# A change to a kernel

A Trainium2 kernel in raw Bass. Each change is traced through the code before it is run; then its result is given, and at the end why.

## The inputs

The reference program's inputs, by name, type and shape:

~~~text
dense_ctx: float32 [2048, 16]
ids: int32 [2048, 16]
tbl_0: float32 [1000, 256]
tbl_1: float32 [1000, 256]
tbl_2: float32 [1250, 256]
tbl_3: float32 [12500, 256]
tbl_4: float32 [1000, 256]
tbl_5: float32 [1250, 256]
tbl_6: float32 [1250, 256]
tbl_7: float32 [1000, 256]
tbl_8: float32 [1000, 256]
tbl_9: float32 [12500, 256]
tbl_10: float32 [1000, 256]
tbl_11: float32 [1000, 256]
tbl_12: float32 [12500, 256]
tbl_13: float32 [12500, 256]
tbl_14: float32 [12500, 256]
tbl_15: float32 [1000, 256]
W_top1: float32 [64, 512]
b_top1: float32 [512]
W_top2: float32 [512, 256]
b_top2: float32 [256]
W_top3: float32 [256, 1]
L0_rec_Ws: float32 [3, 16, 256]
L0_rec_bs: float32 [3, 16]
~~~

## The kernel

This version passes the check below.

~~~python
import concourse.bass as bass
from concourse import mybir
from contextlib import ExitStack
B, F, E, L, O = 2048, 16, 256, 3, 16
DENSE, H1, H2 = 16, 512, 256
P = 128
NB = B // P
NC = E // P
FB = 4
NK = F // FB
COLS = F * P
BANK = FB * P
PIECE = FB * BANK
ROWS = 2 * O
FF = F * F
LAST = NB - 1
PAIRS = [(f, g, c) for f, g in ((0, 1), (0, 2), (1, 2), (0, 3), (1, 3), (2, 3)) for c in range(NC)]
NP = len(PAIRS)
RING = 4
HALF = O // 2
NZ = 4
LAYER_AFTER = (2, 3, 8, 10)
BY_SCALAR = 6
NIN = L * O + DENSE
QUARTER = O // 4
SCALAR_SUMS = (8, 9)
GROUPS = ["A", "squares", "B", "inner", "C"]
NG = len(GROUPS)
RELUS = 2
CHUNKS = [(0, 4), (4, 3), (7, 3), (10, 3), (13, 2), (15, 1)]
NCHUNK = len(CHUNKS)
NJOBS = 8
TOP_SLOTS = (
    (None, (0, None), (1, None), (2, None), (3, None)),
    ((4, None), (5, (0, 1)), (5, (2, 3)), None, None),
    ((6, (0, 1)), (6, (2, 3)), None, (7, None), None),
)
TOP_SLOTS_LAST = (TOP_SLOTS[1][0], TOP_SLOTS[1][1], TOP_SLOTS[1][2], TOP_SLOTS[2][0], TOP_SLOTS[2][1])
WIDE = 4 * P
def block_order(t):
    return (0, 1, 2, 3) if t == 0 else (0, 2, 1, 3)
def turn(t, k, c):
    return NK * NC * t + NC * block_order(t).index(k) + c + 1
def pair(t, f, g, c):
    return NP * t + PAIRS.index((f, g, c)) + 1
def clipped(t, group):
    return NG * t + GROUPS.index(group) + 1
def top_slots(t):
    if t == LAST:
        return [(NCHUNK - 3, *job) for job in TOP_SLOTS_LAST]
    slots = [None] * 5
    for n, (first, tiles) in enumerate(CHUNKS[:-2]):
        at = t - (first + tiles + 1)
        if 0 <= at < len(TOP_SLOTS):
            slots = [(n, *job) if job else None for job in TOP_SLOTS[at]]
    return slots
def top_ends(t, slot):
    job = top_slots(t)[slot]
    return job and job[2] != (0, 1) and job[:2]
def tower(nc, tables, ids, dense, w0, wu, bias0, bias12, identity, pick0, w_top1, w_top2, w_top3, b_top1, b_top2,
          out):
    f32, i32, u32 = mybir.dt.float32, mybir.dt.int32, mybir.dt.uint32
    ALU = mybir.AluOpType
    ACT = mybir.ActivationFunctionType
    ctx = ExitStack()
    with ctx:
        def sb(name, shape, dt=f32):
            return ctx.enter_context(nc.sbuf_tensor(name, shape, dt))
        def sem(name):
            return ctx.enter_context(nc.semaphore(name))
        gathered = sb("gathered", [P, 2, F, E])
        xt = sb("xt", [P, 2, NC, COLS])
        squares = sb("squares", [P, NC, COLS])
        prods = sb("prods", [P, RING, PIECE])
        inner = sb("inner", [P, NC, NK, 2, 3 * P])
        relus = sb("relus", [P, RELUS, BANK])
        u_all = sb("u_all", [P, BANK])
        u_sb = sb("u_sb", [P, 2, L - 1, O, F])
        zprods = sb("zprods", [P, L - 1, O, F, F])
        zt = sb("zt", [P, NB, NIN])
        ztop = sb("ztop", [NIN, WIDE])
        idx = sb("idx", [P, NB * F], i32)
        w0_sb = sb("w0_sb", [P, 2, NC, ROWS])
        wu_sb = sb("wu_sb", [P, NC, ROWS])
        bias0_sb = sb("bias0_sb", [P, 1])
        bias0x2 = sb("bias0x2", [P, 1])
        bias12_sb = sb("bias12_sb", [P, 2 * O])
        ident = sb("ident", [P, P])
        pick0_sb = sb("pick0_sb", [P, O])
        wt1 = sb("wt1", [NIN, H1])
        wt2 = sb("wt2", [P, 4, H2])
        wt3 = sb("wt3", [P, 2, ROWS])
        bt1 = sb("bt1", [P, 4])
        bt2 = sb("bt2", [P, 2])
        h1 = sb("h1", [P, 4, WIDE])
        h2 = sb("h2", [P, 2, WIDE])
        y = sb("y", [1, WIDE])
        zero = sb("zero", [P, 1])
        ps = [ctx.enter_context(nc.psum_tensor(f"ps{i}", [P, BANK], f32)) for i in range(8)]
        ps_x, ps_pairs, ps_misc, ps_z = ps[0:4], ps[4], ps[5], ps[6:8]
        idx_loaded = sem("idx_loaded")
        ident_loaded = sem("ident_loaded")
        consts_loaded = sem("consts_loaded")
        top_loaded = sem("top_loaded")
        rows_loaded = [[sem(f"rows_loaded{r}{k}") for k in range(NK)] for r in range(2)]
        bias_ready = sem("bias_ready")
        block_done = sem("block_done")
        xt_ready = sem("xt_ready")
        pair_ready = sem("pair_ready")
        pair_done = sem("pair_done")
        first_inner_ready = sem("first_inner_ready")
        inner_ready = sem("inner_ready")
        inner_done = sem("inner_done")
        squares_ready = sem("squares_ready")
        squares_done = sem("squares_done")
        clip_ready = sem("clip_ready")
        added = sem("added")
        u_done = sem("u_done")
        u_kept = sem("u_kept")
        u_turned = sem("u_turned")
        u_ready = sem("u_ready")
        dense_loaded = sem("dense_loaded")
        zprods_ready = sem("zprods_ready")
        zsummed = sem("zsummed")
        z1_ready = sem("z1_ready")
        zscaled = sem("zscaled")
        zero_set = sem("zero_set")
        last_ready = sem("last_ready")
        scalar_summed = sem("scalar_summed")
        vector_summed = sem("vector_summed")
        vector_top = sem("vector_top")
        top_done = sem("top_done")
        top_ready = sem("top_ready")
        stored = sem("stored")
        block = ctx.enter_context(nc.Block())
        NCONST, NTOP = 5, 5
        def x_bank(k, c):
            return ps_x[c if k % 2 == 0 else NC + c]
        def top_bank(n, j):
            return (ps_misc, *ps_x, ps_misc, ps_pairs, ps_misc)[j] if n >= NCHUNK - 2 else ps_misc
        def columns(t, k, c):
            return xt[:, t % 2, c, BANK * k:BANK * (k + 1)]
        def over_g(ap):
            return ap.rearrange("p (f b) -> p f b", f=FB).unsqueeze(2).to_broadcast([P, FB, FB, P])
        def over_f(ap):
            return ap.rearrange("p (g b) -> p g b", g=FB).unsqueeze(1).to_broadcast([P, FB, FB, P])
        def piece(ap):
            return ap.rearrange("p (f g b) -> p f g b", f=FB, g=FB)
        def inner_product(engine, t, d, k0, k1):
            x = xt[:, t % 2, :, :].rearrange("p c (k n) -> p c k n", k=NK)[:, :, k0:k1, :]
            n = P * (FB - d)
            into = inner[:, :, k0:k1, min(d, 2) - 1, :]
            into = into[:, :, :, 2 * P:3 * P] if d == 3 else into[:, :, :, 0:n]
            return engine.tensor_tensor(into, x[:, :, :, 0:n], x[:, :, :, P * d:P * d + n], ALU.mult)
        @block.gpsimd
        def _(pool):
            pool.wait_ge(idx_loaded, 16)
            def gather(t, blocks):
                for k in blocks:
                    if t >= 2:
                        pool.wait_ge(block_done, turn(t - 2, k, NC - 1))
                    for f in range(FB * k, FB * (k + 1)):
                        pool.indirect_dma_start(
                            out=gathered[:, t % 2, f, :], out_offset=None, in_=tables[f],
                            in_offset=bass.IndirectOffsetOnAxis(ap=idx[:, F * t + f:F * t + f + 1].bitcast(u32),
                                                                axis=0),
                        ).then_inc(rows_loaded[t % 2][k], 16)
            def inner_products(t):
                pool.wait_ge(xt_ready, NK * NC * (t + 1))
                pool.wait_ge(inner_done, t)
                for d in range(1, FB):
                    inner_product(nc.gpsimd, t, d, 0, NK).then_inc(inner_ready, 1)
            gather(0, block_order(0))
            gather(1, block_order(1))
            for t in range(1, NB):
                ahead = 2 if t == 1 else 3
                if t + 1 < NB:
                    gather(t + 1, block_order(t + 1)[:ahead])
                inner_products(t)
                if t + 1 < NB:
                    gather(t + 1, block_order(t + 1)[ahead:])
        @block.sync
        def _(sp):
            sp.dma_start(idx[:], ids).then_inc(idx_loaded, 16)
            sp.dma_start(ident[:], identity).then_inc(ident_loaded, 16)
            for dst, src in ((w0_sb[:], w0), (wu_sb[:], wu), (bias0_sb[:], bias0), (bias12_sb[:], bias12),
                             (pick0_sb[:], pick0)):
                sp.dma_start(dst, src).then_inc(consts_loaded, 16)
            sp.wait_ge(block_done, NC * 2)
            sp.dma_start(zt[:, :, L * O:NIN], dense).then_inc(dense_loaded, 16)
            for dst, src in ((wt1[:], w_top1), (wt2[:], w_top2), (wt3[:], w_top3), (bt1[:], b_top1),
                             (bt2[:], b_top2)):
                sp.dma_start(dst, src).then_inc(top_loaded, 16)
            def store(n):
                first, tiles = CHUNKS[n]
                sp.wait_ge(top_ready, NJOBS * (n + 1) - (3 if n == NCHUNK - 1 else 0))
                sp.dma_start(out[first:first + tiles, :].rearrange("a p -> (a p)").unsqueeze(0),
                             y[:, 0:P * tiles]).then_inc(stored, 16)
            for n in range(NCHUNK):
                store(n)
            sp.wait_ge(stored, 16 * NCHUNK)
        @block.vector
        def _(dve):
            def product(t, n):
                f, g, c = PAIRS[n]
                dve.wait_ge(xt_ready, max(turn(t, f, c), turn(t, g, c)))
                if NP * t + n >= RING:
                    dve.wait_ge(pair_done, NP * t + n - RING + 1)
                nc.vector.tensor_tensor(piece(prods[:, (NP * t + n) % RING, :]), over_f(x_bank(g, c)[:, :]),
                                        over_g(columns(t, f, c)), ALU.mult).then_inc(pair_ready, 1)
            def layer_product(s, i):
                n = NZ * s + i
                layer, half = i // 2, i % 2
                if layer == 0:
                    dve.wait_ge(u_ready, s + 1)
                    dve.wait_ge(added, NG * (s + 1))
                else:
                    dve.wait_ge(z1_ready, s + 1)
                if s:
                    dve.wait_ge(zsummed, n - NZ + 1)
                gs = F - BY_SCALAR if layer else F
                z = ps_z[s % 2][:, O * layer:O * layer + gs]
                outputs = slice(HALF * half, HALF * (half + 1))
                u = u_sb[:, s % 2, layer, outputs, :]
                nc.vector.tensor_tensor(zprods[:, layer, outputs, 0:gs, :],
                                        z.unsqueeze(1).unsqueeze(3).to_broadcast([P, HALF, gs, F]),
                                        u.unsqueeze(2).to_broadcast([P, HALF, gs, F]),
                                        ALU.mult).then_inc(zprods_ready, 1)
            nc.vector.memset(zero[:], 0.0).then_inc(zero_set, 1)
            dve.wait_ge(zero_set, 1)
            dve.wait_ge(xt_ready, NC)
            for d in range(1, FB):
                inner_product(nc.vector, 0, d, 0, 1).then_inc(first_inner_ready, 1)
            for t in range(NB):
                for n in range(NP):
                    if t == 0 and n == 2 * NZ:
                        dve.wait_ge(xt_ready, NK * NC)
                        for d in range(1, FB):
                            inner_product(nc.vector, 0, d, 1, NK).then_inc(first_inner_ready, 1)
                    product(t, n)
                    if t and n in LAYER_AFTER:
                        layer_product(t - 1, LAYER_AFTER.index(n))
            def last_product(layer, q):
                z = zt[:, LAST, O:2 * O] if layer else ps_z[LAST % 2][:, 0:O]
                if q == 0 and layer == 0:
                    dve.wait_ge(u_ready, NB)
                    dve.wait_ge(added, NG * NB)
                if q == 0 and layer:
                    dve.wait_ge(scalar_summed, 1)
                    dve.wait_ge(vector_summed, 1)
                dve.wait_ge(zsummed, NZ * (LAST - 1) + 2 * layer + q // 2 + 1)
                outputs = slice(QUARTER * q, QUARTER * (q + 1))
                nc.vector.tensor_tensor(zprods[:, layer, outputs, :, :],
                                        z.unsqueeze(1).unsqueeze(3).to_broadcast([P, QUARTER, F, F]),
                                        u_sb[:, LAST % 2, layer, outputs, :].unsqueeze(2).to_broadcast(
                                            [P, QUARTER, F, F]), ALU.mult).then_inc(last_ready, 1)
            def last_sums(layer):
                dve.wait_ge(last_ready, 4 * (layer + 1))
                for o in range(SCALAR_SUMS[layer], O):
                    z = zprods[:, layer, o, :, :].rearrange("p g f -> p (g f)")
                    n = O * layer + o
                    last = nc.vector.scalar_tensor_tensor(z, z, bias12_sb[:, n:n + 1], zero[:].to_broadcast([P, FF]),
                                                          ALU.add, ALU.max, accum_out=zt[:, LAST, O + n:O + n + 1])
                last.then_inc(vector_summed, 1)
            def last_top(j):
                n = NCHUNK - 1
                dve.wait_ge(top_done, NJOBS * n + j + 1)
                into, bias = (h1[:, j - 1, 0:P], bt1[:, j - 1:j]) if j < 5 else (h2[:, j - 5, 0:P], bt2[:, j - 5:j - 4])
                nc.vector.tensor_scalar(into, top_bank(n, j)[:, 0:P], bias, 0.0, ALU.add,
                                        ALU.max).then_inc(vector_top, 1)
            for layer in range(L - 1):
                for q in range(4):
                    last_product(layer, q)
                last_sums(layer)
            for j in (2, 4, 6):
                last_top(j)
        @block.scalar
        def _(act):
            act.wait_ge(consts_loaded, 16 * NCONST)
            nc.scalar.activation(bias0x2[:], bias0_sb[:], ACT.Copy, scale=2.0).then_inc(bias_ready, 1)
            def evacuate(t, k, c):
                act.wait_ge(block_done, turn(t, k, c))
                if t >= 2 and k == 0 and c == 0:
                    act.wait_ge(pair_ready, NP * (t - 1))
                    act.wait_ge(inner_ready, (FB - 1) * (t - 2))
                if t >= 1 and k == 0 and c == 0:
                    act.wait_ge(u_done, t)
                nc.scalar.activation(columns(t, k, c), x_bank(k, c)[:, :], ACT.Copy).then_inc(xt_ready, 1)
            def square(t, c):
                if t and c == 0:
                    act.wait_ge(squares_done, t)
                act.wait_ge(xt_ready, turn(t, NK - 1, c))
                nc.scalar.activation(squares[:, c, :], xt[:, t % 2, c, :], ACT.Square).then_inc(squares_ready, 1)
            def clip(t, group):
                n = clipped(t, group) - 1
                if group == "squares":
                    act.wait_ge(squares_done, t + 1)
                elif group == "inner":
                    act.wait_ge(inner_done, t + 1)
                else:
                    act.wait_ge(pair_done, NP * t + 4 * ("ABC".index(group) + 1))
                if n >= RELUS:
                    act.wait_ge(added, n - RELUS + 1)
                width = {"squares": 2 * P, "inner": 3 * P}.get(group, BANK)
                bank = ps_misc if group in ("squares", "inner") else ps_pairs
                once = group == "squares"
                if n == 0:
                    act.wait_ge(bias_ready, 1)
                nc.scalar.activation(relus[:, n % RELUS, 0:width], bank[:, 0:width], ACT.Relu,
                                     bias=(bias0_sb if once else bias0x2)[:, 0:1],
                                     scale=1.0 if once else 2.0).then_inc(clip_ready, 1)
            def keep_u(s):
                act.wait_ge(u_done, s + 1)
                nc.scalar.activation(u_all[:, :], ps_misc[:, :], ACT.Copy).then_inc(u_kept, 1)
            def keep_turned_u(s):
                act.wait_ge(u_turned, s + 1)
                if s >= 2:
                    act.wait_ge(zprods_ready, NZ * (s - 1))
                for j in range(NK):
                    u = ps_misc[:, :].rearrange("p (i j l o) -> p j l o i", i=FB, j=NK, l=2)[:, j, :, :, :]
                    last = nc.scalar.activation(u_sb[:, s % 2, :, :, FB * j:FB * (j + 1)], u, ACT.Copy)
                last.then_inc(u_ready, 1)
            def layer_sum(s, i, start=0, stop=HALF):
                n = NZ * s + i
                layer, half = i // 2, i % 2
                if start == 0:
                    act.wait_ge(zprods_ready, n + 1)
                    if layer:
                        act.wait_ge(zscaled, s + 1)
                for m in range(start, stop):
                    o = O * layer + HALF * half + m
                    z = zprods[:, layer, HALF * half + m, :, :]
                    last = nc.scalar.activation(z, z, ACT.Relu, bias=bias12_sb[:, o:o + 1],
                                                accum_out=zt[:, s, O + o:O + o + 1])
                if stop == HALF:
                    last.then_inc(zsummed, 1)
            def keep_z(s):
                act.wait_ge(zsummed, NZ * s + 2)
                nc.scalar.activation(ps_z[s % 2][:, O:2 * O], zt[:, s, O:2 * O], ACT.Copy)
                nc.scalar.activation(zt[:, s, 0:O], ps_z[s % 2][:, 0:O], ACT.Copy).then_inc(z1_ready, 1)
            def scale_u(s):
                act.wait_ge(z1_ready, s + 1)
                for g in range(F - BY_SCALAR, F):
                    last = nc.scalar.activation(zprods[:, 1, :, g, :], u_sb[:, s % 2, 1, :, :], ACT.Copy,
                                                scale=zt[:, s, O + g:O + g + 1])
                last.then_inc(zscaled, 1)
            def top(n, j):
                act.wait_ge(top_done, NJOBS * n + j + 1)
                bank, width = top_bank(n, j), P * CHUNKS[n][1]
                if j == 0:
                    done = nc.scalar.activation(ztop[:, 0:width], bank[0:NIN, 0:width], ACT.Copy)
                elif j < 5:
                    done = nc.scalar.activation(h1[:, j - 1, 0:width], bank[:, 0:width], ACT.Relu,
                                                bias=bt1[:, j - 1:j])
                elif j < 7:
                    done = nc.scalar.activation(h2[:, j - 5, 0:width], bank[:, 0:width], ACT.Relu,
                                                bias=bt2[:, j - 5:j - 4])
                else:
                    if n:
                        act.wait_ge(stored, 16 * n)
                    done = nc.scalar.activation(y[0:1, 0:width], bank[0:1, 0:width], ACT.Copy)
                done.then_inc(top_ready, 1)
            def top_slot(t, slot):
                if top_ends(t, slot):
                    act.wait_ge(top_loaded, 16 * NTOP)
                    top(*top_ends(t, slot))
            for k in range(3):
                for c in range(NC):
                    evacuate(0, k, c)
            for t in range(NB):
                steps, more = t >= 1, t + 1 < NB
                if steps:
                    evacuate(t, 1, 1)
                    clip(t - 1, "C")
                if t >= 2:
                    layer_sum(t - 2, 3, 2, 4)
                evacuate(t, 3, 0)
                if t >= 2:
                    layer_sum(t - 2, 3, 4)
                evacuate(t, 3, 1)
                square(t, 0)
                keep_u(t)
                square(t, 1)
                keep_turned_u(t)
                if steps:
                    layer_sum(t - 1, 0, 0, 4)
                clip(t, "A")
                if steps:
                    layer_sum(t - 1, 0, 4)
                clip(t, "squares")
                if steps:
                    layer_sum(t - 1, 1, 0, 2)
                if more:
                    evacuate(t + 1, 0, 0)
                top_slot(t, 0)
                if steps:
                    layer_sum(t - 1, 1, 2, 5)
                if more:
                    evacuate(t + 1, 0, 1)
                top_slot(t, 1)
                if steps:
                    layer_sum(t - 1, 1, 5)
                    keep_z(t - 1)
                if more:
                    evacuate(t + 1, 2, 0)
                top_slot(t, 2)
                clip(t, "B")
                if more:
                    evacuate(t + 1, 2, 1)
                if steps:
                    scale_u(t - 1)
                clip(t, "inner")
                if steps:
                    layer_sum(t - 1, 2, 0, 4)
                top_slot(t, 3)
                if steps:
                    layer_sum(t - 1, 2, 4)
                top_slot(t, 4)
                if more:
                    evacuate(t + 1, 1, 0)
                if steps:
                    layer_sum(t - 1, 3, 0, 2)
            def last_sum(layer, o):
                if o % QUARTER == 0:
                    act.wait_ge(last_ready, 4 * layer + o // QUARTER + 1)
                n = O * layer + o
                z = zprods[:, layer, o, :, :]
                done = nc.scalar.activation(z, z, ACT.Relu, bias=bias12_sb[:, n:n + 1],
                                            accum_out=zt[:, LAST, O + n:O + n + 1])
                if o == SCALAR_SUMS[layer] - 1:
                    done.then_inc(scalar_summed, 1)
            clip(LAST, "C")
            layer_sum(LAST - 1, 3, 2)
            top(NCHUNK - 3, NJOBS - 1)
            for layer in range(L - 1):
                for o in range(SCALAR_SUMS[layer]):
                    if o % 2 == 0 and o < 2 * 4:
                        top(NCHUNK - 2, 4 * layer + o // 2)
                    last_sum(layer, o)
                if layer == 0:
                    act.wait_ge(last_ready, 4)
                    nc.scalar.activation(zt[:, LAST, 0:O], ps_z[LAST % 2][:, 0:O], ACT.Copy)
            for j in (0, 1, 3, 5, 7):
                top(NCHUNK - 1, j)
        @block.tensor
        def _(pe):
            pe.wait_ge(ident_loaded, 16)
            def transposes(t, k, c):
                r = t % 2
                pe.wait_ge(rows_loaded[r][k], 16 * FB * (t // 2 + 1))
                if k == 2:
                    pe.wait_ge(xt_ready, turn(t, 0, c))
                elif k == 3:
                    pe.wait_ge(pair_ready, pair(t, 0, 1, c))
                elif t:
                    pe.wait_ge(pair_ready, pair(t - 1, k + 1, k + 2, c))
                for i in range(FB):
                    last = nc.tensor.transpose(x_bank(k, c)[:, P * i:P * (i + 1)],
                                               gathered[:, r, FB * k + i, P * c:P * (c + 1)], ident[:])
                last.then_inc(block_done, 1)
            def misc_free(t, what):
                if what == "u":
                    if t:
                        pe.wait_ge(clip_ready, clipped(t - 1, "inner"))
                    for slot in (3, 4):
                        if t and top_ends(t - 1, slot):
                            n, j = top_ends(t - 1, slot)
                            pe.wait_ge(top_ready, NJOBS * n + j + 1)
                elif what == "squares":
                    pe.wait_ge(u_ready, t + 1)
                else:
                    pe.wait_ge(clip_ready, clipped(t, "squares"))
            def contract(t, n):
                part, group = n // 2 % 2, n // 4
                c = n % NC
                pe.wait_ge(pair_ready, NP * t + n + 1)
                if n % 4 == 0 and (t or group):
                    pe.wait_ge(clip_ready, clipped(t, "ABC"[group - 1]) if group else clipped(t - 1, "C"))
                for q in range(FB):
                    last = nc.tensor.matmul(ps_pairs[ROWS * q:ROWS * (q + 1), :], w0_sb[:, part, c, :],
                                            prods[:, (NP * t + n) % RING, BANK * q:BANK * (q + 1)],
                                            start=(part == c == 0), stop=(part == 1 and c == NC - 1))
                last.then_inc(pair_done, 1)
            def contract_squares(t):
                misc_free(t, "squares")
                for c in range(NC):
                    pe.wait_ge(squares_ready, NC * t + c + 1)
                    for part in range(2):
                        for q in range(FB):
                            f = FB * q + 2 * part
                            last = nc.tensor.matmul(ps_misc[ROWS * q:ROWS * (q + 1), 0:2 * P], w0_sb[:, part, c, :],
                                                    squares[:, c, P * f:P * (f + 2)],
                                                    start=(part == c == 0), stop=(part == 1 and c == NC - 1))
                last.then_inc(squares_done, 1)
            def contract_inner(t):
                misc_free(t, "inner")
                for slot in range(3):
                    if top_ends(t, slot):
                        n, j = top_ends(t, slot)
                        pe.wait_ge(top_ready, NJOBS * n + j + 1)
                if t:
                    pe.wait_ge(inner_ready, (FB - 1) * t)
                else:
                    pe.wait_ge(first_inner_ready, 2 * (FB - 1))
                for part in range(2):
                    for c in range(NC):
                        for q in range(FB):
                            last = nc.tensor.matmul(ps_misc[ROWS * q:ROWS * (q + 1), 0:3 * P], w0_sb[:, part, c, :],
                                                    inner[:, c, q, part, :],
                                                    start=(part == c == 0), stop=(part == 1 and c == NC - 1))
                last.then_inc(inner_done, 1)
            def add_sums(t, group):
                n = clipped(t, group) - 1
                pe.wait_ge(clip_ready, n + 1)
                if group == "A" and t >= 2:
                    pe.wait_ge(zprods_ready, NZ * (t - 1))
                count = {"squares": 2, "inner": 3}.get(group, FB)
                for i in range(count):
                    last = nc.tensor.matmul(ps_z[t % 2][:, 0:O], relus[:, n % RELUS, P * i:P * (i + 1)], pick0_sb[:],
                                            start=(group == "A" and i == 0), stop=(group == "C" and i == count - 1))
                last.then_inc(added, 1)
            def make_u(s):
                misc_free(s, "u")
                pe.wait_ge(xt_ready, NK * NC * (s + 1))
                for c in range(NC):
                    for j in range(NK):
                        last = nc.tensor.matmul(ps_misc[ROWS * j:ROWS * (j + 1), :], wu_sb[:, c, :],
                                                xt[:, s % 2, c, BANK * j:BANK * (j + 1)],
                                                start=(c == 0), stop=(c == NC - 1))
                last.then_inc(u_done, 1)
            def turn_u(s):
                pe.wait_ge(u_kept, s + 1)
                for i in range(FB):
                    last = nc.tensor.transpose(ps_misc[:, P * i:P * (i + 1)], u_all[:, P * i:P * (i + 1)], ident[:])
                last.then_inc(u_turned, 1)
            def top(n, j, parts=None, behind=None):
                first, tiles = CHUNKS[n]
                bank, width = top_bank(n, j), P * tiles
                if behind and (parts is None or 0 in parts):
                    pe.wait_ge(clip_ready, clipped(*behind))
                    if NJOBS * n + j:
                        pe.wait_ge(top_ready, NJOBS * n + j)
                elif j < 2:
                    pe.wait_ge(top_ready, NJOBS * n + j)
                if j == 0:
                    if first + tiles == NB:
                        pe.wait_ge(scalar_summed, L - 1)
                        pe.wait_ge(vector_summed, L - 1)
                    else:
                        pe.wait_ge(zsummed, NZ * (first + tiles))
                    pe.wait_ge(dense_loaded, 16)
                    for t in range(tiles):
                        done = nc.tensor.transpose(bank[0:NIN, P * t:P * (t + 1)], zt[:, first + t, :], ident[:])
                    done.then_inc(top_done, 1)
                    return
                if j < 5:
                    pe.wait_ge(top_loaded, 16 * NTOP)
                    nc.tensor.matmul(bank[:, 0:width], wt1[:, P * (j - 1):P * j], ztop[:, 0:width],
                                     start=True, stop=True).then_inc(top_done, 1)
                    return
                weights, h, count = (wt2, h1, 4) if j < 7 else (wt3, h2, 2)
                into = bank[:, 0:width] if j < 7 else bank[0:ROWS, 0:width]
                for c in parts or range(count):
                    if n < NCHUNK - 1:
                        pe.wait_ge(top_ready, NJOBS * n + (c + 2 if j < 7 else 6 + c))
                    elif c % 2 == 0:
                        pe.wait_ge(top_ready, NJOBS * n + (2 + c // 2 if j < 7 else 4))
                    else:
                        pe.wait_ge(vector_top, c // 2 + 1 if j < 7 else 3)
                    m = weights[:, c, P * (j - 5):P * (j - 4)] if j < 7 else weights[:, c, :]
                    done = nc.tensor.matmul(into, m, h[:, c, 0:width], start=(c == 0), stop=(c == count - 1))
                    if c == count - 1:
                        done.then_inc(top_done, 1)
            def top_slot(t, slot):
                if top_slots(t)[slot]:
                    n, j, parts = top_slots(t)[slot]
                    top(n, j, parts, behind=(t, "squares" if slot < 3 else "inner"))
            for k in range(3):
                for c in range(NC):
                    transposes(0, k, c)
            pe.wait_ge(consts_loaded, 16 * NCONST)
            for t in range(NB):
                steps, more = t >= 1, t + 1 < NB
                if steps:
                    transposes(t, 1, 1)
                    contract(t - 1, NP - 1)
                    transposes(t, 3, 0)
                    add_sums(t - 1, "C")
                    contract(t, 0)
                else:
                    contract(t, 0)
                    transposes(t, 3, 0)
                transposes(t, 3, 1)
                contract(t, 1)
                make_u(t)
                contract(t, 2)
                turn_u(t)
                contract(t, 3)
                contract_squares(t)
                add_sums(t, "A")
                if more:
                    transposes(t + 1, 0, 0)
                contract(t, 4)
                add_sums(t, "squares")
                top_slot(t, 0)
                if more:
                    transposes(t + 1, 0, 1)
                contract(t, 5)
                top_slot(t, 1)
                contract(t, 6)
                if more:
                    transposes(t + 1, 2, 0)
                top_slot(t, 2)
                contract(t, 7)
                if more:
                    transposes(t + 1, 2, 1)
                contract_inner(t)
                contract(t, 8)
                add_sums(t, "B")
                top_slot(t, 3)
                contract(t, 9)
                add_sums(t, "inner")
                top_slot(t, 4)
                if more:
                    transposes(t + 1, 1, 0)
                contract(t, 10)
            contract(LAST, NP - 1)
            add_sums(LAST, "C")
            top(NCHUNK - 3, NJOBS - 1, behind=(LAST, "inner"))
            for n in (NCHUNK - 2, NCHUNK - 1):
                for j in range(NJOBS):
                    top(n, j)
def kernel(**inputs):
    import numpy as np
    import concourse.bacc as bacc
    from concourse import mybir as mb
    from concourse.bass_utils import run_bass_kernel_spmd
    f4 = np.float32
    get = lambda n: np.asarray(inputs[n])
    Ws, bs = get("L0_rec_Ws"), get("L0_rec_bs")
    wt = Ws.reshape(L, O, NC, P).transpose(3, 2, 0, 1)
    o = np.arange(O)
    w0 = np.zeros((P, 2, NC, ROWS), f4)
    w0[:, 0, :, :O] = w0[:, 1, :, O:] = wt[:, :, 0]
    wu = np.ascontiguousarray(wt[:, :, 1:]).reshape(P, NC, ROWS)
    pick0 = np.ascontiguousarray(np.broadcast_to(np.eye(O, dtype=f4), (P // O, O, O))).reshape(P, O)
    w_top3 = np.zeros((P, 2, ROWS), f4)
    w_top3[:, :, 0] = get("W_top3").reshape(2, P).T
    arrays = {f"tbl_{f}": get(f"tbl_{f}") for f in range(F)} | {
        "ids": np.ascontiguousarray(get("ids").reshape(NB, P, F).transpose(1, 0, 2)).reshape(P, NB * F),
        "dense": np.ascontiguousarray(get("dense_ctx").reshape(NB, P, DENSE).transpose(1, 0, 2)),
        "w0": w0,
        "wu": wu,
        "bias0": np.ascontiguousarray(np.broadcast_to(bs[0], (P // O, O))).reshape(P, 1),
        "bias12": np.ascontiguousarray(np.broadcast_to(bs[1:].reshape(1, 2 * O), (P, 2 * O))),
        "identity": np.eye(P, dtype=f4),
        "pick0": pick0,
        "w_top1": get("W_top1"),
        "w_top2": np.ascontiguousarray(get("W_top2").reshape(4, P, H2).transpose(1, 0, 2)),
        "w_top3": w_top3,
        "b_top1": np.ascontiguousarray(get("b_top1").reshape(4, P).T),
        "b_top2": np.ascontiguousarray(get("b_top2").reshape(2, P).T),
    }
    nc = bacc.Bacc("TRN2", target_bir_lowering=False, num_devices=1)
    aps = [nc.dram_tensor(f"in_{n}", a.shape, mb.dt.from_np(a.dtype), kind="ExternalInput").ap()
           for n, a in arrays.items()]
    out = nc.dram_tensor("out_y", (NB, P), mb.dt.float32, kind="ExternalOutput").ap()
    tower(nc, aps[:F], *aps[F:], out)
    r = run_bass_kernel_spmd(nc, [{f"in_{n}": a for n, a in arrays.items()}], core_ids=[0])
    return np.asarray(r.results[0]["out_y"]).reshape(B, 1)
~~~

## The check

Each version is built for the chip and then run in the instruction-level simulator with its race detector on. The run must end, and the outputs must be finite and agree with the reference within bounds. A version can fail by a data race, a semaphore race, a deadlock, NaN or inf, wrong values, a read of memory that it has not written, or a refusal by the build. The simulator fills memory that was never written with NaN and refuses most reads of bytes that still belong to an earlier tile.

## Change 1, to the kernel above

~~~diff
--- before.py
+++ after.py
@@ -20,10 +20,12 @@
 HALF = O // 2
 NZ = 4
 LAYER_AFTER = (2, 3, 8, 10)
+LAYER_AFTER_LAST = (2, 3, 8, 11)
+SHARED = 5
 BY_SCALAR = 6
 NIN = L * O + DENSE
 QUARTER = O // 4
-SCALAR_SUMS = (8, 9)
+SCALAR_SUMS = (7, 8)
 GROUPS = ["A", "squares", "B", "inner", "C"]
 NG = len(GROUPS)
 RELUS = 2
@@ -58,7 +60,7 @@
     job = top_slots(t)[slot]
     return job and job[2] != (0, 1) and job[:2]
 def tower(nc, tables, ids, dense, w0, wu, bias0, bias12, identity, pick0, w_top1, w_top2, w_top3, b_top1, b_top2,
-          out):
+          b_row2, w_row3, out):
     f32, i32, u32 = mybir.dt.float32, mybir.dt.int32, mybir.dt.uint32
     ALU = mybir.AluOpType
     ACT = mybir.ActivationFunctionType
@@ -96,12 +98,16 @@
         h2 = sb("h2", [P, 2, WIDE])
         y = sb("y", [1, WIDE])
         zero = sb("zero", [P, 1])
+        y_last = sb("y_last", [P, 1])
+        w_row, weighted = squares[:, 0, 0:H2], squares[:, 1, 0:H2]
+        b_row, ones = squares[0:1, 0, H2:2 * H2], squares[0:1, 0, 2 * H2:2 * H2 + P]
         ps = [ctx.enter_context(nc.psum_tensor(f"ps{i}", [P, BANK], f32)) for i in range(8)]
         ps_x, ps_pairs, ps_misc, ps_z = ps[0:4], ps[4], ps[5], ps[6:8]
         idx_loaded = sem("idx_loaded")
         ident_loaded = sem("ident_loaded")
         consts_loaded = sem("consts_loaded")
         top_loaded = sem("top_loaded")
+        last_loaded = sem("last_loaded")
         rows_loaded = [[sem(f"rows_loaded{r}{k}") for k in range(NK)] for r in range(2)]
         bias_ready = sem("bias_ready")
         block_done = sem("block_done")
@@ -125,10 +131,13 @@
         z1_ready = sem("z1_ready")
         zscaled = sem("zscaled")
         zero_set = sem("zero_set")
+        z0_kept = sem("z0_kept")
         last_ready = sem("last_ready")
+        pool_ready = sem("pool_ready")
         scalar_summed = sem("scalar_summed")
         vector_summed = sem("vector_summed")
         vector_top = sem("vector_top")
+        y_ready = sem("y_ready")
         top_done = sem("top_done")
         top_ready = sem("top_ready")
         stored = sem("stored")
@@ -152,6 +161,12 @@
             into = inner[:, :, k0:k1, min(d, 2) - 1, :]
             into = into[:, :, :, 2 * P:3 * P] if d == 3 else into[:, :, :, 0:n]
             return engine.tensor_tensor(into, x[:, :, :, 0:n], x[:, :, :, P * d:P * d + n], ALU.mult)
+        def last_product(engine, layer, q, u):
+            z = ps_z[LAST % 2][:, 0:O] if layer == 0 and engine is nc.vector else zt[:, LAST, O * layer:O * (layer + 1)]
+            outputs = slice(QUARTER * q, QUARTER * (q + 1))
+            return engine.tensor_tensor(zprods[:, layer, outputs, :, :],
+                                        z.unsqueeze(1).unsqueeze(3).to_broadcast([P, QUARTER, F, F]),
+                                        u[:, outputs, :].unsqueeze(2).to_broadcast([P, QUARTER, F, F]), ALU.mult)
         @block.gpsimd
         def _(pool):
             pool.wait_ge(idx_loaded, 16)
@@ -179,6 +194,15 @@
                 inner_products(t)
                 if t + 1 < NB:
                     gather(t + 1, block_order(t + 1)[ahead:])
+            for layer in range(L - 1):
+                if layer == 0:
+                    pool.wait_ge(u_ready, NB)
+                    pool.wait_ge(z0_kept, 1)
+                else:
+                    pool.wait_ge(scalar_summed, 1)
+                    pool.wait_ge(vector_summed, 2)
+                pool.wait_ge(zsummed, NZ * (LAST - 1) + 2 * layer + 2)
+                last_product(nc.gpsimd, layer, 3, u_sb[:, LAST % 2, layer, :, :]).then_inc(pool_ready, 1)
         @block.sync
         def _(sp):
             sp.dma_start(idx[:], ids).then_inc(idx_loaded, 16)
@@ -193,11 +217,17 @@
                 sp.dma_start(dst, src).then_inc(top_loaded, 16)
             def store(n):
                 first, tiles = CHUNKS[n]
-                sp.wait_ge(top_ready, NJOBS * (n + 1) - (3 if n == NCHUNK - 1 else 0))
+                sp.wait_ge(top_ready, NJOBS * (n + 1))
                 sp.dma_start(out[first:first + tiles, :].rearrange("a p -> (a p)").unsqueeze(0),
                              y[:, 0:P * tiles]).then_inc(stored, 16)
-            for n in range(NCHUNK):
+            for n in range(NCHUNK - 1):
+                if n == NCHUNK - 3:
+                    sp.wait_ge(squares_done, NB)
+                    sp.dma_start(w_row, w_row3).then_inc(last_loaded, 16)
+                    sp.dma_start(squares[0:1, 0, H2:2 * H2 + P], b_row2).then_inc(last_loaded, 16)
                 store(n)
+            sp.wait_ge(y_ready, 1)
+            sp.dma_start(out[LAST, :].unsqueeze(1), y_last[:]).then_inc(stored, 16)
             sp.wait_ge(stored, 16 * NCHUNK)
         @block.vector
         def _(dve):
@@ -238,42 +268,50 @@
                         for d in range(1, FB):
                             inner_product(nc.vector, 0, d, 1, NK).then_inc(first_inner_ready, 1)
                     product(t, n)
-                    if t and n in LAYER_AFTER:
-                        layer_product(t - 1, LAYER_AFTER.index(n))
-            def last_product(layer, q):
-                z = zt[:, LAST, O:2 * O] if layer else ps_z[LAST % 2][:, 0:O]
-                if q == 0 and layer == 0:
-                    dve.wait_ge(u_ready, NB)
-                    dve.wait_ge(added, NG * NB)
-                if q == 0 and layer:
-                    dve.wait_ge(scalar_summed, 1)
-                    dve.wait_ge(vector_summed, 1)
-                dve.wait_ge(zsummed, NZ * (LAST - 1) + 2 * layer + q // 2 + 1)
-                outputs = slice(QUARTER * q, QUARTER * (q + 1))
-                nc.vector.tensor_tensor(zprods[:, layer, outputs, :, :],
-                                        z.unsqueeze(1).unsqueeze(3).to_broadcast([P, QUARTER, F, F]),
-                                        u_sb[:, LAST % 2, layer, outputs, :].unsqueeze(2).to_broadcast(
-                                            [P, QUARTER, F, F]), ALU.mult).then_inc(last_ready, 1)
+                    after = LAYER_AFTER_LAST if t == LAST else LAYER_AFTER
+                    if t and n in after:
+                        layer_product(t - 1, after.index(n))
+            def add_bias_clip_sum(s, layer, o):
+                z = zprods[:, layer, o, :, :].rearrange("p g f -> p (g f)")
+                n = O * layer + o
+                return nc.vector.scalar_tensor_tensor(z, z, bias12_sb[:, n:n + 1], zero[:].to_broadcast([P, FF]),
+                                                      ALU.add, ALU.max, accum_out=zt[:, s, O + n:O + n + 1])
             def last_sums(layer):
-                dve.wait_ge(last_ready, 4 * (layer + 1))
+                dve.wait_ge(last_ready, 3 * (layer + 1))
                 for o in range(SCALAR_SUMS[layer], O):
-                    z = zprods[:, layer, o, :, :].rearrange("p g f -> p (g f)")
-                    n = O * layer + o
-                    last = nc.vector.scalar_tensor_tensor(z, z, bias12_sb[:, n:n + 1], zero[:].to_broadcast([P, FF]),
-                                                          ALU.add, ALU.max, accum_out=zt[:, LAST, O + n:O + n + 1])
+                    if o == 3 * QUARTER:
+                        dve.wait_ge(pool_ready, layer + 1)
+                    last = add_bias_clip_sum(LAST, layer, o)
                 last.then_inc(vector_summed, 1)
             def last_top(j):
                 n = NCHUNK - 1
                 dve.wait_ge(top_done, NJOBS * n + j + 1)
-                into, bias = (h1[:, j - 1, 0:P], bt1[:, j - 1:j]) if j < 5 else (h2[:, j - 5, 0:P], bt2[:, j - 5:j - 4])
-                nc.vector.tensor_scalar(into, top_bank(n, j)[:, 0:P], bias, 0.0, ALU.add,
+                nc.vector.tensor_scalar(h1[:, j - 1, 0:P], top_bank(n, j)[:, 0:P], bt1[:, j - 1:j], 0.0, ALU.add,
                                         ALU.max).then_inc(vector_top, 1)
+            dve.wait_ge(zprods_ready, NZ * LAST)
+            dve.wait_ge(zscaled, LAST)
+            for o in range(HALF + SHARED, O):
+                last = add_bias_clip_sum(LAST - 1, 1, o)
+            last.then_inc(vector_summed, 1)
             for layer in range(L - 1):
-                for q in range(4):
-                    last_product(layer, q)
+                if layer == 0:
+                    dve.wait_ge(u_ready, NB)
+                    dve.wait_ge(added, NG * NB)
+                else:
+                    dve.wait_ge(u_turned, NB + 1)
+                    dve.wait_ge(scalar_summed, 1)
+                    dve.wait_ge(vector_summed, 2)
+                for q in range(3):
+                    dve.wait_ge(zsummed, NZ * (LAST - 1) + 2 * layer + q // 2 + 1)
+                    u = ps_z[(LAST - 1) % 2][:, :].rearrange("p (f l o) -> p l o f", f=F, l=L - 1)[:, layer, :, :]
+                    last_product(nc.vector, layer, q, u if layer else u_sb[:, LAST % 2, layer, :, :]).then_inc(
+                        last_ready, 1)
                 last_sums(layer)
-            for j in (2, 4, 6):
+            for j in (2, 4):
                 last_top(j)
+            dve.wait_ge(top_done, NJOBS * (NCHUNK - 1) + 6)
+            nc.vector.scalar_tensor_tensor(weighted, ps_z[LAST % 2][:, 0:H2], zero[:, 0:1], w_row, ALU.max,
+                                           ALU.mult, accum_out=y_last[:]).then_inc(y_ready, 1)
         @block.scalar
         def _(act):
             act.wait_ge(consts_loaded, 16 * NCONST)
@@ -327,12 +365,14 @@
                     act.wait_ge(zprods_ready, n + 1)
                     if layer:
                         act.wait_ge(zscaled, s + 1)
+                if stop == HALF and s == LAST - 1 and i == NZ - 1:
+                    stop = SHARED
                 for m in range(start, stop):
                     o = O * layer + HALF * half + m
                     z = zprods[:, layer, HALF * half + m, :, :]
                     last = nc.scalar.activation(z, z, ACT.Relu, bias=bias12_sb[:, o:o + 1],
                                                 accum_out=zt[:, s, O + o:O + o + 1])
-                if stop == HALF:
+                if stop == HALF or m == SHARED - 1 and s == LAST - 1 and i == NZ - 1:
                     last.then_inc(zsummed, 1)
             def keep_z(s):
                 act.wait_ge(zsummed, NZ * s + 2)
@@ -418,11 +458,11 @@
                 top_slot(t, 4)
                 if more:
                     evacuate(t + 1, 1, 0)
-                if steps:
+                if steps and more:
                     layer_sum(t - 1, 3, 0, 2)
             def last_sum(layer, o):
                 if o % QUARTER == 0:
-                    act.wait_ge(last_ready, 4 * layer + o // QUARTER + 1)
+                    act.wait_ge(last_ready, 3 * layer + o // QUARTER + 1)
                 n = O * layer + o
                 z = zprods[:, layer, o, :, :]
                 done = nc.scalar.activation(z, z, ACT.Relu, bias=bias12_sb[:, n:n + 1],
@@ -430,6 +470,9 @@
                 if o == SCALAR_SUMS[layer] - 1:
                     done.then_inc(scalar_summed, 1)
             clip(LAST, "C")
+            layer_sum(LAST - 1, 3, 0, 2)
+            act.wait_ge(added, NG * NB)
+            nc.scalar.activation(zt[:, LAST, 0:O], ps_z[LAST % 2][:, 0:O], ACT.Copy).then_inc(z0_kept, 1)
             layer_sum(LAST - 1, 3, 2)
             top(NCHUNK - 3, NJOBS - 1)
             for layer in range(L - 1):
@@ -437,10 +480,7 @@
                     if o % 2 == 0 and o < 2 * 4:
                         top(NCHUNK - 2, 4 * layer + o // 2)
                     last_sum(layer, o)
-                if layer == 0:
-                    act.wait_ge(last_ready, 4)
-                    nc.scalar.activation(zt[:, LAST, 0:O], ps_z[LAST % 2][:, 0:O], ACT.Copy)
-            for j in (0, 1, 3, 5, 7):
+            for j in (0, 1, 3):
                 top(NCHUNK - 1, j)
         @block.tensor
         def _(pe):
@@ -545,9 +585,11 @@
                 if j == 0:
                     if first + tiles == NB:
                         pe.wait_ge(scalar_summed, L - 1)
-                        pe.wait_ge(vector_summed, L - 1)
+                        pe.wait_ge(vector_summed, L)
                     else:
                         pe.wait_ge(zsummed, NZ * (first + tiles))
+                        if first + tiles == LAST:
+                            pe.wait_ge(vector_summed, 1)
                     pe.wait_ge(dense_loaded, 16)
                     for t in range(tiles):
                         done = nc.tensor.transpose(bank[0:NIN, P * t:P * (t + 1)], zt[:, first + t, :], ident[:])
@@ -561,16 +603,27 @@
                 weights, h, count = (wt2, h1, 4) if j < 7 else (wt3, h2, 2)
                 into = bank[:, 0:width] if j < 7 else bank[0:ROWS, 0:width]
                 for c in parts or range(count):
-                    if n < NCHUNK - 1:
-                        pe.wait_ge(top_ready, NJOBS * n + (c + 2 if j < 7 else 6 + c))
-                    elif c % 2 == 0:
-                        pe.wait_ge(top_ready, NJOBS * n + (2 + c // 2 if j < 7 else 4))
-                    else:
-                        pe.wait_ge(vector_top, c // 2 + 1 if j < 7 else 3)
+                    pe.wait_ge(top_ready, NJOBS * n + (c + 2 if j < 7 else 6 + c))
                     m = weights[:, c, P * (j - 5):P * (j - 4)] if j < 7 else weights[:, c, :]
                     done = nc.tensor.matmul(into, m, h[:, c, 0:width], start=(c == 0), stop=(c == count - 1))
                     if c == count - 1:
                         done.then_inc(top_done, 1)
+            def last_top():
+                n = NCHUNK - 1
+                into = ps_z[LAST % 2][:, 0:H2]
+                pe.wait_ge(last_loaded, 16 * 2)
+                pe.wait_ge(z0_kept, 1)
+                pe.wait_ge(last_ready, 3)
+                nc.tensor.matmul(into, ones, b_row, start=True, stop=False)
+                for j in range(5):
+                    top(n, j)
+                for c in range(4):
+                    if c % 2 == 0:
+                        pe.wait_ge(top_ready, NJOBS * n + 2 + c // 2)
+                    else:
+                        pe.wait_ge(vector_top, c // 2 + 1)
+                    last = nc.tensor.matmul(into, h1[:, c, 0:P], wt2[:, c, :], start=False, stop=(c == 3))
+                last.then_inc(top_done, 1)
             def top_slot(t, slot):
                 if top_slots(t)[slot]:
                     n, j, parts = top_slots(t)[slot]
@@ -627,9 +680,14 @@
             contract(LAST, NP - 1)
             add_sums(LAST, "C")
             top(NCHUNK - 3, NJOBS - 1, behind=(LAST, "inner"))
-            for n in (NCHUNK - 2, NCHUNK - 1):
-                for j in range(NJOBS):
-                    top(n, j)
+            pe.wait_ge(zprods_ready, NZ * LAST)
+            for i in range(FB):
+                last = nc.tensor.transpose(ps_z[(LAST - 1) % 2][:, P * i:P * (i + 1)], u_all[:, P * i:P * (i + 1)],
+                                           ident[:])
+            last.then_inc(u_turned, 1)
+            for j in range(NJOBS):
+                top(NCHUNK - 2, j)
+            last_top()
 def kernel(**inputs):
     import numpy as np
     import concourse.bacc as bacc
@@ -660,6 +718,8 @@
         "w_top3": w_top3,
         "b_top1": np.ascontiguousarray(get("b_top1").reshape(4, P).T),
         "b_top2": np.ascontiguousarray(get("b_top2").reshape(2, P).T),
+        "b_row2": np.concatenate([get("b_top2"), np.ones(P, f4)]).reshape(1, H2 + P),
+        "w_row3": np.ascontiguousarray(np.broadcast_to(get("W_top3").reshape(1, H2), (P, H2))),
     }
     nc = bacc.Bacc("TRN2", target_bir_lowering=False, num_devices=1)
     aps = [nc.dram_tensor(f"in_{n}", a.shape, mb.dt.from_np(a.dtype), kind="ExternalInput").ap()
~~~

### Trace

1. Diff in order.
- Constants: `LAYER_AFTER_LAST`, `SHARED = 5`, `SCALAR_SUMS = (7, 8)`.
- Buffers: `y_last` [P,1]. `w_row`, `weighted`, `b_row` and `ones` alias `squares`.
- Semaphores: `last_loaded`, `z0_kept`, `pool_ready`, `y_ready`.
- `last_product` becomes shared. Pool takes quarter 3 of each layer, DVE takes quarters 0 to 2.
- SP loads the two new rows, and the last store comes from `y_last`.
- DVE sums outputs 13..15 of layer 1 for s=14. Its layer 1 product takes u from `ps_z[0]`.
- ACT copies z0 earlier, and `layer_sum(14,3)` is moved and shortened.
- PE gets an extra u transpose into `ps_z[0]` and a new `last_top` in `ps_z[1]`.

2. Does the load over `squares` hit live data? SP waits `squares_done` >= 16, so PE has finished reading tile 15, and PE itself had waited for ACT's writes. `w_row` is columns 0:256; the bias and ones are 256:640 of partition 0, and 384 elements match `b_row2` (1,384). PE waits `last_loaded` 32, the full sum of two DMAs. DVE reads `w_row` after `top_done` 46, which follows that wait. Closed.

3. Counts for the shared s=14 sum. `layer_sum(14,3,0,2)` runs m=0,1 with no increment. `layer_sum(14,3,2)` turns stop into 5, runs m=2..4, and `m == SHARED - 1` increments `zsummed` to 60. DVE does outputs 13,14,15 after `zprods_ready` 60 and `zscaled` 15, raising `vector_summed` to 1. The last tile's layers raise it to 2 and 3. PE waits 1 for the chunk ending at 15, and L=3 for chunk 5. The counts match.

4. WAR on `zprods`. Pool's layer 0 quarter 3 (outputs 12..15) waits `zsummed` 58, the end of `layer_sum(14,1)`. Its layer 1 waits 60 and `vector_summed` 2, covering output 12 (ACT) and 13..15 (DVE). DVE quarters 0 and 1 of layer 1 wait 59, quarter 2 waits 60. Every old reader is covered. DVE reads Pool's outputs only after `pool_ready` at o == 12, and ACT stops at o=6 and o=7. `last_ready` is 3 per layer, and ACT waits 1, 2, 4, 5.

5. Is u from `ps_z[0]` in the right order? A column there is i*128 + j*32 + l*16 + o, while the true feature is 4j+i. The new view takes f = 4i+j. That permutes f, but each output sums relu over all g and f, so the value is unchanged apart from rounding. `u_all` still holds s=15. PE waits `zprods_ready` 60 before overwriting bank 6, and ACT's `keep_z(14)` precedes it through `z1_ready`. `u_turned` reaches 17, which DVE awaits.

6. Operand legality. Pool takes z from `zt` and u from `u_sb`, with no PSUM. Each new DVE instruction has at most one PSUM tensor input. The bias matmul has K=1, both operands at partition 0, output 128x256 in one bank. The matmul of `h1[:, c, 0:P]` with `wt2[:, c, :]` gives batch by 256. The final max with 0, times `w_row`, summed, gives one value per partition, and `out[LAST, :].unsqueeze(1)` is [128,1].

7. `last_top` counts. `top_done` is 40 after chunk 4, 45 after j=4, 46 at the end; DVE waits 46. ACT's j=0,1,3 give `top_ready` 41, 42, 43, and PE waits 42 and 43. DVE's j=2,4 give `vector_top` 1 and 2. The group opened in bank 7 is not cleared, because j=0..4 use `ps_misc` and `ps_x`. `stored` reaches 96.

8. Deadlock? PE's wait on `zprods_ready` 60 needs DVE `product(15,11)`, which needs `pair_done` 188, already issued. ACT's wait on `added` 80 comes after its own `clip(LAST, "C")`. PE `top(3,7)` comes before the new PE wait. Pool waits on `z0_kept`, which depends on neither Pool's last products nor the last DVE products. No cycle.

9. Space by sum: large buffers and constants come to about 211,690 bytes, padding perhaps 200 more, under about 208 KiB. `y_last` adds 4 bytes before padding. It fits.

10. Bank 7, `ps_z[LAST % 2]`, after `add_sums(LAST, "C")`. Removed from ACT: `act.wait_ge(last_ready, 4)` before the copy of `ps_z[LAST % 2][:, 0:O]`. Now it is `act.wait_ge(added, NG * NB)` and then the copy. DVE waits `u_ready` 16, `added` 80 and `zsummed` 57 (58 for quarter 2), then reads `ps_z[LAST % 2][:, 0:O]` in quarters 0, 1 and 2. Does anything order these readers? `z0_kept` is awaited by Pool and PE, never by DVE. `last_ready` is awaited by ACT only later, in `last_sum`. `zsummed` 57 and 58 were raised much earlier. So nothing orders the ACT read against the DVE reads.

11. Can they coincide? Both are released by `added` = 80. DVE has by then probably finished its three short sums, since PE must still run `contract(15,11)`, ACT the clip, and PE the sums. ACT has two 256-element sums after the clip, then the copy. A DVE quarter is 1024 elements per partition, about 1.1 µs each, so the copy can well fall inside one. The Trainium skill's PSUM page says two engines on one bank and quadrant collide, ScalarE read against VectorE read included, with wrong data for readers. The removed wait was otherwise redundant, as `last_ready` >= 1 already implied `added`; it kept exactly these reads apart. `product` also waits for evacuation of the g block before reading its bank.

12. PE's overwrite of bank 7 waits both `z0_kept` and `last_ready` 3, so write against read is closed. Elsewhere ACT and DVE use separate banks: `ps_x` is split by j, and bank 6 is read only by DVE.

13. Weighing. Values, counts, space and progress close. The one open place is bank 7, read by ACT's z0 copy and DVE's layer 0 products with no order. It is a PSUM bank conflict if the race detector counts reads against reads, which the printed lines do not settle. If it counts only pairs with a write, the version should pass. The forecast is the bank conflict, with substantial doubt.

Verdict before the run: it fails with a data race (chance of passing: 45 in 100).

### Result

The version failed with a data race.

~~~text
PsumBankConflict: PSUM bank conflict (core 0): DVE READ(ps7) and the earlier Activation READ(ps7) both use PSUM bank 7, partitions 0-31, and nothing orders them: the earlier instruction is Activation instruction #947 and engine DVE is only synchronized with Activation instructions through #944.
Prior Instruction I-3388 : ACT Activation wait:S[added]>=80 out=[dt.float32@zt_set+960:[[1024, 128], [1, 16]]] in=[dt.float32@ps7_set:[[512, 128], [1, 16]], 0, 1, 0] func=ActivationFunctionType.Copy  update:S[z0_kept]++1
Current Instruction I-1790 : DVE TensorTensor wait:S[zsummed]>=57 out=[dt.float32@zprods_set:[[8192, 128], [1, 1024]]] in=[dt.float32@ps7_set:[[512, 128], [0, 4], [1, 16], [0, 16]], dt.float32@u_sb_set+512:[[1024, 128], [16, 4], [0, 16], [1, 16]]] op=AluOpType.mult  update:S[last_ready]++1
~~~

## Trying a fix

Step 10 found it: ACT's z0 copy (I-3388, raising `z0_kept`) and DVE's first layer 0 product (I-1790) both read ps7 after `added` 80, unordered. A repair must put `z0_kept` before DVE's three quarters; the reverse order would delay the copy that Pool awaits.

~~~diff
--- before.py
+++ after.py
@@ -298,4 +298,5 @@
                     dve.wait_ge(u_ready, NB)
                     dve.wait_ge(added, NG * NB)
+                    dve.wait_ge(z0_kept, 1)
                 else:
                     dve.wait_ge(u_turned, NB + 1)
~~~

DVE's three bank 7 products now follow the only ACT read there, and PE's bias matmul already waits for `z0_kept` and `last_ready` 3. The copy needs `zprods_ready` 60, `zscaled` 15 and `added` 80, all raised without the last DVE products, so no cycle forms. No count or buffer changes. What remains is a fault that the first stop hid, in the new DVE, Pool or final bank 7 work; a recount of their waits found none. Chance of passing: 88 in 100.

The patched version passed the check.

The run confirms that the wait on `z0_kept` clears the conflict and that nothing else in the checked version fails; a chip run was not made. It is a cure. It gives up any overlap of ACT's copy with DVE's first product. The try's "must" is too strong: ACT could instead wait for `last_ready` 3 before its copy, which would order the same reads but hold Pool back. The forecast's "the only ACT read there" is false: `keep_z(13)` also reads bank 7, ordered before by `z1_ready` 14.

## Why change 1 failed

The deciding rule is in the Trainium skill's PSUM page: two engines that use one bank and quadrant must be ordered, two reads included.

Before the change, `act.wait_ge(last_ready, 4)` held ACT's copy behind all four DVE layer 0 products.

A chip would be harmed when the reads overlap: the page reports an error status and wrong data for colliding ScalarE and VectorE reads. This kernel on a chip: not run.

The trace in hindsight. The forecast before the run was right. Step 10 decided it: it named the pair, the removed wait, and the missing DVE wait on `z0_kept`. Step 11's two sums after the clip agree with #944 and #947.

Taken for the whole kernel, step 12 is false in "Elsewhere ACT and DVE use separate banks" and in "bank 6 is read only by DVE". In the loop, `evacuate` and `product` both read the `ps_x` banks, ordered by `xt_ready` one way and by `pair_ready` and `block_done` the other. ACT's `keep_z(14)` reads `ps_z[s % 2][:, 0:O]`, which is bank 6. That read is ordered by `zsummed` 58 before it and `z1_ready` 15 after it, so no fault follows.

The recount holds: 211,688 bytes before padding, `pair_done` 188, `top_done` 46, `vector_summed` 3, `stored` 96.

The result settles step 13's doubt: the checker does count a read against a read. The patched version, which keeps the whole change, also clears the doubts on values, space and progress in the simulator.

To carry over. When one engine's PSUM access is added or moved, or its wait is replaced, list every other engine's accesses to that bank and quadrant, reads included. Check that a wait still orders each pair, even where the old wait looks redundant for data.
